# A change to a kernel

A Trainium2 kernel in Tile. Each change is traced through the code before it is run; then its result is given, and at the end why.

## The inputs

The reference program's inputs, by name, type and shape:

~~~text
x: float32 [3125, 256]
src: int32 [103125]
dst: int32 [103125]
edge_attr_16: float32 [103125, 16]
edge_attr_4: float32 [103125, 4]
L0_gnn_Wp: float32 [256, 256]
L0_gnn_a_src: float32 [1, 8, 32]
L0_gnn_a_trg: float32 [1, 8, 32]
L0_gnn_Wskip: float32 [256, 256]
L0_gnn_bias: float32 [256]
L0_mix_Wqkv: float32 [256, 768]
L0_mix_Wproj: float32 [256, 256]
L0_mix_bproj: float32 [256]
L0_mix_ln_g: float32 [256]
L0_mix_ln_b: float32 [256]
L0_mix_Wg1: float32 [256, 64]
L0_mix_bg1: float32 [64]
L0_mix_Wg2: float32 [64, 256]
L0_mix_bg2: float32 [256]
L0_ffn_gamma: float32 [256]
L0_ffn_beta: float32 [256]
L0_ffn_Wr: float32 [256, 8]
L0_ffn_br: float32 [8]
L0_ffn_W1: float32 [8, 256, 512]
L0_ffn_b1: float32 [8, 512]
L0_ffn_W2: float32 [8, 512, 256]
L0_ffn_b2: float32 [8, 256]
L1_gnn_W1: float32 [4, 64, 256]
L1_gnn_a1: float32 [4, 128]
L1_gnn_W2: float32 [256, 256]
L1_gnn_a2: float32 [512]
L1_mix_Wq: float32 [256, 256]
L1_mix_Wk: float32 [256, 256]
L1_mix_Wv: float32 [256, 256]
L1_mix_Wm: float32 [256, 256]
L1_mix_W1: float32 [512, 512]
L1_mix_W2: float32 [512, 256]
L1_mix_g1: float32 [256]
L1_mix_b1: float32 [256]
L1_mix_g2: float32 [256]
L1_mix_b2: float32 [256]
L1_ffn_sW1: float32 [256, 256]
L1_ffn_sb1: float32 [256]
L1_ffn_sW2: float32 [256, 128]
L1_ffn_sb2: float32 [128]
L1_ffn_sW3: float32 [128, 256]
L1_ffn_sb3: float32 [256]
L1_ffn_eW1: float32 [4, 256, 128]
L1_ffn_eb1: float32 [4, 128]
L1_ffn_eW2: float32 [4, 128, 64]
L1_ffn_eb2: float32 [4, 64]
L1_ffn_eW3: float32 [4, 64, 256]
L1_ffn_eb3: float32 [4, 256]
L1_ffn_gW: float32 [256, 4]
L1_ffn_gb: float32 [4]
L2_gnn_W: float32 [256, 256]
L2_gnn_att_src: float32 [4, 64]
L2_gnn_att_dst: float32 [4, 64]
L2_gnn_bias: float32 [256]
L2_gnn_gamma: float32 [256]
L2_gnn_beta: float32 [256]
L2_mix_Wq: float32 [256, 256]
L2_mix_Wkv: float32 [512, 256]
L2_mix_Wproj: float32 [256, 256]
L2_mix_bproj: float32 [256]
L2_ffn_Wr: float32 [256, 8]
L2_ffn_br: float32 [8]
L2_ffn_W1: float32 [8, 256, 256]
L2_ffn_b1: float32 [8, 256]
L2_ffn_g1: float32 [8, 256]
L2_ffn_be1: float32 [8, 256]
L2_ffn_m1: float32 [8, 256]
L2_ffn_v1: float32 [8, 256]
L2_ffn_W2: float32 [8, 256, 256]
L2_ffn_b2: float32 [8, 256]
L2_ffn_g2: float32 [8, 256]
L2_ffn_be2: float32 [8, 256]
L2_ffn_m2: float32 [8, 256]
L2_ffn_v2: float32 [8, 256]
L2_ffn_Wo: float32 [8, 256, 256]
L2_ffn_bo: float32 [8, 256]
L3_gnn_W_n: float32 [256, 256]
L3_gnn_attn_l: float32 [8, 32, 4]
L3_gnn_attn_r: float32 [8, 32, 4]
L3_gnn_attn_m: float32 [8, 16, 4]
L3_mix_kln_weight: float32 [8, 1, 32]
L3_mix_kln_bias: float32 [8, 1, 32]
L3_mix_vln_weight: float32 [8, 1, 32]
L3_mix_vln_bias: float32 [8, 1, 32]
L3_ffn_W1: float32 [256, 1024]
L3_ffn_b1: float32 [1024]
L3_ffn_Wg: float32 [1024, 8]
L3_ffn_bg: float32 [8]
L3_ffn_Wd: float32 [8, 1024, 256]
L3_ffn_bd: float32 [8, 256]
~~~

## The kernel

This version passes the check below. Parts that the changes do not touch are left out, as marked.

~~~python
from contextlib import ExitStack
import numpy as np
import concourse.bacc as bacc
import concourse.bass as bass
import concourse.tile as tile
from concourse import mybir
from concourse.bass_utils import run_bass_kernel_spmd
F32 = mybir.dt.float32
BF16 = mybir.dt.bfloat16
I32 = mybir.dt.int32
I16 = mybir.dt.int16
U8 = mybir.dt.uint8
AF = mybir.ActivationFunctionType
OP = mybir.AluOpType
AX = mybir.AxisListType
PSUM = bass.MemoryType.PSUM
DRAM = bass.MemoryType.DRAM
P = 128
N = 3125
TP = 125
NT = N // TP
C = 256
# ... lines 23 to 26 left out
NCH = NE // CH
HI = 25
ER = 16
BIG = 1e30
NED = 33 * N
NS = -(-N // P)
GN = 5
NG = N // GN
SEG = 256
ROW = 32
NR = EP // ROW
KEYS = HI * GN
PIECES0 = 93
SC = 8
NE2 = 808
# ... lines 42 to 51 stand in the diff
    return bass.AP(tensor=ap.tensor, offset=ap.offset + offset, ap=[list(d) for d in dims])
class Net:
    def __init__(self, ctx, tc, ins):
        self.tc, self.nc, self.ins = tc, tc.nc, ins
        self.ctx = ctx
        nc = self.nc
        self.const = ctx.enter_context(tc.tile_pool(name="const", bufs=1))
        self.dram = ctx.enter_context(tc.tile_pool(name="dram", bufs=1, space=DRAM))
        self.norms = ctx.enter_context(tc.tile_pool(name="norms", bufs=7))
        c = self.const
        d = c.tile([P, P], F32, name="freeminuspart")
        nc.gpsimd.iota(d, pattern=[[1, P]], base=0, channel_multiplier=-1, allow_small_or_imprecise_dtypes=True)
        self.ident = c.tile([P, P], F32, name="ident")
        nc.vector.tensor_scalar(self.ident, d, 0.0, None, op0=OP.is_equal)
        self.below = c.tile([P, P], F32, name="below")
        nc.vector.tensor_scalar(self.below, d, 0.0, None, op0=OP.is_lt)
        self.above = c.tile([P, P], F32, name="above")
        nc.vector.tensor_scalar(self.above, d, 0.0, None, op0=OP.is_gt)
# ... lines 70 to 77 left out
    def sort_edges(self):
# ... lines 79 to 81 left out
        with ExitStack() as s:
            c = s.enter_context(tc.tile_pool(name="sort", bufs=1))
            w = s.enter_context(tc.tile_pool(name="sortw", bufs=2))
            ps1 = s.enter_context(tc.tile_pool(name="sortp1", bufs=1, space=PSUM))
# ... lines 86 to 127 left out
            for i, a in enumerate((off, cnt)):
                p_t = ps.tile([HI, P], F32, name="p_em")
                nc.tensor.transpose(p_t, a, self.ident)
                a_t = w.tile([HI, P], F32, name="a_t")
                nc.vector.tensor_copy(a_t, p_t)
                nc.sync.dma_start(self.cnt_d[i].rearrange("(h l) -> h l", l=P), a_t)
            carried = off
            for k in range(NCH):
                cs = slice(k * CH, (k + 1) * CH)
                row = w.tile([P, CH * P], I32, name="row")
                nc.sync.dma_start(row, dview(ins["dst_row"], k * CH * P, [[0, P], [1, CH * P]]))
# ... lines 139 to 179 left out
                for j in range(CH):
                    st = nc.gpsimd.indirect_dma_start(
# ... lines 182 to 185 left out
    def graph(self):
# ... lines 187 to 189 left out
        self.same = c.tile([P, NE], F32, name="same")
# ... lines 191 to 198 left out
        with ExitStack() as s:
# ... lines 200 to 226 left out
            last = w.tile([TP, NT], F32, name="last_n")
# ... lines 228 to 254 left out
        for i, (t0, nt) in enumerate(groups):
# ... lines 256 to 286 left out
    def gnn_nodes(self, name, xT, H, EC):
        nc, tc = self.nc, self.tc
        D = C // H
        HW = H * (D + 1)
# ... lines 291 to 319 left out
        with tc.tile_pool(name="zero", bufs=1) as c:
# ... lines 321 to 329 left out
    def gnn_edges(self, name, H, EC, slope, masked=False):
        nc, tc = self.nc, self.tc
        D = C // H
        HW = H * (D + 1)
        W = HW + EC
# ... lines 335 to 429 left out
    def gnn_gather(self, att, sums, carry, H, eps=None, loop_slope=None):
        nc, tc = self.nc, self.tc
        D = C // H
        HW = H * (D + 1)
# ... lines 434 to 544 left out
        t0, nt = group
        mv = self.norms.tile([TP, 4, 2], F32, name="mv")
        for t in range(nt):
            st = self.norms.tile([TP, nc.vector.BN_STATS_DIM], F32, name="bn_st")
# ... lines 549 to 553 left out
        t0, nt = group
# ... lines 555 to 563 left out
        t0, nt = group
        mv = w.tile([TP, 4, 2], F32, name="mv")
        for t in range(nt):
            st = w.tile([TP, nc.vector.BN_STATS_DIM], F32, name="bn_st")
# ... lines 568 to 577 left out
        _, n, E = v.shape
# ... lines 579 to 586 left out
        at = pool.tile([TP, n], F32, name="at_" + tag)
# ... lines 588 to 592 left out
        _, n, E = v.shape
# ... lines 594 to 612 left out
        _, n, E = v.shape
# ... lines 614 to 621 left out
        _, n, E = p.shape
# ... lines 623 to 639 left out
        _, n, E = wf.shape
# ... lines 641 to 654 left out
        e = pool.tile(shape, F32, name="elu_e" + tag)
# ... lines 656 to 691 left out
            inv = c.tile([P, KC], F32, name="inv")
# ... lines 693 to 748 left out
            p = ps.tile([P, 4, P], F32, name="p_o").rearrange("p a b -> p (a b)")[:TP, :C]
# ... lines 750 to 770 left out
            c = s.enter_context(tc.tile_pool(name="f0", bufs=1))
# ... lines 772 to 793 left out
    def keys_values(self, c, w, x, xn, xT, wkv, work, add=lambda i: None):
# ... lines 795 to 797 left out
        with tc.tile_pool(name="la1", bufs=1, space=PSUM) as ps1, tc.tile_pool(name="la4", bufs=3, space=PSUM) as ps, \
# ... lines 799 to 846 left out
    def mix1(self, x, xn, xT, work=iter(()), results=None):
# ... lines 848 to 866 left out
            def finish(out, num, den, z):
                nc.vector.tensor_scalar(z, den, 1e-6, None, op0=OP.add)
                nc.vector.reciprocal(z, z)
                nc.vector.tensor_mul(out, num, z)
# ... lines 871 to 881 left out
                    p = ps.tile([TP, 2, C], F32, name="p_t")
# ... lines 883 to 891 left out
                    p = ps.tile([P, 512], F32, name="p_t")
# ... lines 893 to 904 left out
                    p = ps.tile([TP, 2, C], F32, name="p_t")
# ... lines 906 to 921 left out
    def elu(self, w, att, t0=0, nt=NT):
# ... lines 923 to 966 left out
            def turned(i):
                nt = GROUPS[i][1]
                p = ps.tile([P, 512], F32, name="p_tr")[:E + 1]
                for t in range(nt):
                    nc.tensor.transpose(p[:, t * TP:(t + 1) * TP], wfs[i][:, t, :], self.ident[:TP, :TP])
                wf = wr.tile([E + 1, 512], F32, name="wf_t")
                nc.scalar.activation(wf[:, :nt * TP], p[:, :nt * TP], AF.Copy)
                return wf
# ... lines 975 to 1015 left out
    def gnn2_out(self, x, xn, att, weights, t0=0, nt=NT):
# ... lines 1017 to 1033 left out
    def mix2(self, x, xn, xT, work=iter(())):
# ... lines 1035 to 1040 left out
            def finish(out, num, den, z):
                nc.vector.tensor_scalar(z, den, 1e-6, None, op0=OP.max)
                nc.vector.reciprocal(z, z)
                nc.vector.tensor_mul(out, num, z)
# ... lines 1045 to 1056 left out
                        p = ps.tile([TP, 2, C], F32, name="p_t")
# ... lines 1058 to 1068 left out
        g, be, m, var, b = (v[:, i] for i in range(5))
# ... lines 1070 to 1084 left out
        w1, w2, wo = ws
# ... lines 1086 to 1090 left out
        t0, nt = GROUPS[0]
        self.layernorm(xn, x, GROUPS[0])
        for k in range(KC):
            p = ps.tile([P, 4, TP], F32, name="p_o")
# ... lines 1095 to 1097 left out
    def ffn2(self, x, xn, xT, weights, tail=None, between=None):
        nc, tc = self.nc, self.tc
        E = 8
        with ExitStack() as s:
            w = s.enter_context(tc.tile_pool(name="f2w", bufs=2, reuse_waits="tile"))
            ws = s.enter_context(tc.tile_pool(name="f2r", bufs=3, reuse_waits="tile"))
            ps = s.enter_context(tc.tile_pool(name="f2p", bufs=2, space=PSUM, reuse_waits="tile"))
# ... lines 1105 to 1183 left out
    def mix3(self, w, ps, x, xn, xT, weights):
        nc = self.nc
        H, D = 8, 32
        kw, kb, vw, vb = weights
# ... lines 1188 to 1192 left out
        for t0, nt in GROUPS:
# ... lines 1194 to 1239 left out
        for t0 in range(0, NT, 2):
# ... lines 1241 to 1292 left out
        with self.tc.tile_pool(name="xt_p", bufs=4, space=PSUM) as ps:
            self.transposed(ps, xT, xn)
    def attend(self, name, xT, H, EC, slope, masked=False):
        self.gnn_nodes(name, xT, H, EC)
        return self.gnn_edges(name, H, EC, slope, masked)
class Dense(Net):
    def prepare(self, pool, xT):
# ... lines 1300 to 1302 left out
        with ExitStack() as s:
            w = s.enter_context(tc.tile_pool(name="prep", bufs=1))
            ps = s.enter_context(tc.tile_pool(name="prepp", bufs=2, space=PSUM))
            ps1 = s.enter_context(tc.tile_pool(name="prep1", bufs=1, space=PSUM))
# ... lines 1307 to 1314 left out
            at = w.tile([TP, GN], F32, name="at")
# ... lines 1316 to 1378 left out
            ends = w.tile([TP, 2, 16], F32, name="ends")
# ... lines 1380 to 1408 left out
    def begin(self, pool, x, xn, xT):
        nc, tc = self.nc, self.tc
        self.ctx_d = self.dram.tile([P, KC * (P + 1)], F32, name="ctx_d")
        with ExitStack() as s:
# ... lines 1413 to 1416 left out
            ps1 = s.enter_context(tc.tile_pool(name="c0c", bufs=1, space=PSUM))
# ... lines 1418 to 1444 left out
        room = (w.tile([TP, C + KC * (P + 1)], F32, name="ekv") if t % 2 else
                w.tile([P, KC, 512], F32, name="xnnT").rearrange("p k f -> p (k f)")[:TP])
# ... lines 1447 to 1457 left out
    def fold_pieces(self, c, w, ps, xT, fold):
        nc = self.nc
        with self.tc.tile_pool(name="foldp", bufs=1, space=PSUM) as ps1:
# ... lines 1461 to 1472 left out
        inv = c.tile([P, KC], F32, name="inv")
# ... lines 1474 to 1490 left out
    def counts(self, pieces, later):
# ... lines 1492 to 1494 left out
        B = 10
        with ExitStack() as s:
            c = s.enter_context(tc.tile_pool(name="cnt", bufs=1))
            w = s.enter_context(tc.tile_pool(name="cntw", bufs=2))
            wo = s.enter_context(tc.tile_pool(name="cnto", bufs=1))
            wf = s.enter_context(tc.tile_pool(name="cntf", bufs=1))
# ... lines 1501 to 1504 left out
            for i in range(2):
                seg.append(w.tile([P, P, 2 * B], BF16, name="oh_lo").rearrange("p a b -> p (a b)").bitcast(F32)[:TP].rearrange("p (g s) -> p g s", s=SEG))
# ... lines 1507 to 1528 left out
            for step, g0 in enumerate(order):
# ... lines 1530 to 1556 left out
                if at + n * GN == 250 or g0 + n == NG:
                    d0, nd = g0 * GN - at, at + n * GN
                    nc.sync.dma_start(self.count_d[:, :, d0:d0 + nd].rearrange("t p d -> p t d"), stage[:, :, :nd])
                    if far is not None:
                        f0 = FAR.index(d0 // 250) * 250
# ... lines 1562 to 1619 left out
    def nodes(self, c, name, H):
        HW = C + H
        return (c.tile([P, NS, HW + 31], F32, name="zs"), c.tile([P, NS, H], F32, name="bar"),
                self.dram.tile([H, N], F32, name="q_" + name))
    def logs(self, c, name, H):
        return c.tile([P, 2, NS, H], F32, name="log_s"), self.dram.tile([H, N], F32, name="log_" + name)
    def node_pieces(self, nodes, name, xT, H, slope, w, ps, logs=None):
        nc = self.nc
        zs, bar, q_d = nodes
        D = C // H
        HW = H * (D + 1)
        gw = self.gnn_weight(w, ps, name, H, "p_a")
        es = w.tile([P, NS, H], F32, name="es")
        nc.gpsimd.memset(es[:, NS - 1, :], 0.0)
        nc.gpsimd.memset(zs[:, NS - 1, :], 0.0)
        nc.gpsimd.memset(zs[:, :, HW:], 0.0)
        yield GROUPS[0][1]
        at = 0
        for t0, nt in GROUPS:
# ... lines 1639 to 1642 left out
            nc.scalar.activation(q, p, AF.Exp, scale=1.0 - slope)
            nc.sync.dma_start(q_d[:, cs], q)
            if logs:
                e = w.tile([P, KC, 512], F32, name="gate")[:H, 0, :nt * TP]
                nc.scalar.activation(e, p, AF.Copy)
                nc.sync.dma_start(logs[1][:, cs], e)
            yield t0 + nt
            while at < NS and min((at + 1) * P, N) <= (t0 + nt) * TP:
# ... lines 1651 to 1654 left out
                zh = zs[:n, t, :HW].rearrange("p (h d) -> p h d", h=H)
                nc.scalar.activation(zh[:, :, :D], p[:n, :C].rearrange("p (h d) -> p h d", h=H), AF.Copy)
                nc.vector.tensor_copy(es[:n, t, :], p[:n, C:])
                yield t0 + nt + (4 if at < NS and min((at + 1) * P, N) > (t0 + nt) * TP else 0)
        nc.scalar.activation(bar, es, AF.Exp, scale=slope - 1.0)
        if logs:
            nc.gpsimd.tensor_copy(logs[0][:, 0], es)
            nc.gpsimd.tensor_scalar(logs[0][:, 1], es, slope - 1.0, None, op0=OP.mult)
        nc.scalar.activation(es, es, AF.Exp)
        nc.vector.tensor_scalar(es, es, 2.0 ** -30, None, op0=OP.mult)
        yield
        for h in range(H):
            zh = zs[:, :, h * (D + 1):(h + 1) * (D + 1)]
            nc.vector.tensor_mul(zh[:, :, :D], zh[:, :, :D], es[:, :, h:h + 1].to_broadcast([P, NS, D]))
            nc.vector.tensor_copy(zh[:, :, D], es[:, :, h])
            if h % 2:
                yield
    def dense_nodes(self, c, name, xT, H, slope):
        nodes = self.nodes(c, name, H)
        with self.tc.tile_pool(name="dn", bufs=1) as w, self.tc.tile_pool(name="dnp", bufs=4, space=PSUM) as ps:
            for _ in self.node_pieces(nodes, name, xT, H, slope, w, ps):
                pass
        return nodes
    def beside(self, c, name, xT, H, slope, mix):
        nodes = self.nodes(c, name, H)
        with self.tc.tile_pool(name="dn", bufs=1) as w, self.tc.tile_pool(name="dnp", bufs=1, space=PSUM) as ps:
            work = self.node_pieces(nodes, name, xT, H, slope, w, ps)
            mix(work)
            for _ in work:
                pass
        return nodes
    def weigh(self, w, q, bar, a, n, K, width=875):
        pt = w.tile([P, width], F32, name="pt")
        self.nc.vector.scalar_tensor_tensor(pt[:K, :n], q, bar, a[:K, :n], op0=OP.max, op1=OP.mult)
        return pt
    def count_tile(self, w, t, d0, n, loops, width=875):
        nc = self.nc
        K = min(P, N - t * P)
        a = w.tile([P, width], U8, name="a")
        nc.sync.dma_start(a[:K, :n], self.count_d[t, :K, d0:d0 + n])
        if loops:
            lo, hi = max(t * P, d0), min(t * P + K, d0 + n)
            if lo < hi:
                nc.vector.tensor_add(a[:K, lo - d0:hi - d0], a[:K, lo - d0:hi - d0], self.ident[:K, lo - t * P:hi - t * P])
        return a, K
    def dense_pairs(self, att, nodes, then):
        nc, tc = self.nc, self.tc
        H, D = 8, 32
        W = D + 1
# ... lines 1704 to 1789 stand in the diff
                K = min(P, N - t * P)
                a = fars.pop(m)
# ... lines 1792 to 1798 stand in the diff
                    out.append(f)
# ... lines 1800 to 1843 stand in the diff
                    if n:
                        near_sums(n - 1)
# ... lines 1846 to 1851 stand in the diff
        W = D + 1
        zs, bar, q_d = nodes
        with ExitStack() as s:
            wq = s.enter_context(tc.tile_pool(name="daq", bufs=6))
            wa = s.enter_context(tc.tile_pool(name="daa", bufs=4))
            wp = s.enter_context(tc.tile_pool(name="dap", bufs=7))
            wo = s.enter_context(tc.tile_pool(name="dao", bufs=1))
            ps1 = s.enter_context(tc.tile_pool(name="dap1", bufs=1, space=PSUM))
            ps = s.enter_context(tc.tile_pool(name="dapp", bufs=2, space=PSUM))
            work = iter(())
            for t0, nt in ((0, 6), (6, 6), (12, 6), (18, 7)):
                d0, n = t0 * TP, nt * TP
                half = (nt + 1) // 2
                banks = [(0, half * TP), (half * TP, n)]
                qs = []
                for i in range(4):
                    qs.append(wq.tile([P, 875], F32, name="q_head"))
                    nc.scalar.dma_start(qs[i][:, :n], dview(q_d, i * N + d0, [[0, P], [1, n]]))
                acc = [ps1.tile([P, 2, 512], F32, name=f"acc{i}") for i in range(3)]
                with tc.manual_schedule(engines={mybir.EngineType.PE}):
                    for t in range(NS):
                        a, K = self.count_tile(wa, t, d0, n, loops)
                        pts = [self.weigh(wp, qs[i][:K, :n], bar[:K, t, i:i + 1], a, n, K) for i in range(4)]
                        st = dict(start=(t == 0), stop=(t == NS - 1))
                        for i0 in (0, 2):
                            for b, (b0, b1) in enumerate(banks):
                                for i in range(i0, i0 + 2):
                                    nc.tensor.matmul(acc[i // 2][64 * (i % 2):64 * (i % 2) + 64, b, :b1 - b0],
                                                     zs[:K, t, i * W:i * W + 64], pts[i][:K, b0:b1], **st)
                        for b, (b0, b1) in enumerate(banks):
                            for i in range(4):
                                z = i * W + D
                                nc.tensor.matmul(acc[2][32 * i:32 * i + 32, b, :b1 - b0],
                                                 zs[:K, t, z:z + 32], pts[i][:K, b0:b1], **st)
                        next(work, None)
                for _ in work:
                    pass
                os = []
                for i, p in enumerate(acc):
                    o = wo.tile([P, 2, 512], F32, name=f"o{i}")
                    for b, (b0, b1) in enumerate(banks):
                        nc.scalar.activation(o[:, b, :b1 - b0], p[:, b, :b1 - b0], AF.Copy)
                    os.append(o)
                if early and t0 + nt == NT:
                    early(ps)
                for t in range(nt):
                    b, at = divmod(t, half)
                    p = ps.tile([TP, 3, P], F32, name="p_o")
                    for i, o in enumerate(os):
                        nc.tensor.transpose(p[:, i, :], o[:, b, at * TP:(at + 1) * TP], self.ident)
                    inv = wo.tile([TP, 4], F32, name="inv")
                    v = p[:, :2, :].rearrange("p i (j d) -> p (i j) d", d=64)
                    den = p[:, 2, :].rearrange("p (i j) -> p i j", j=32)[:, :, 0]
                    nc.vector.tensor_scalar(inv, den, 1e-30, None, op0=OP.max)
                    nc.vector.reciprocal(inv, inv)
                    o = att[:, t0 + t, :].rearrange("p (h d) -> p h d", h=4)
                    nc.vector.tensor_mul(o, v, inv[:, :, None].to_broadcast([TP, 4, D]))
                work = then(t0, nt)
            if early:
                return work
            for _ in work:
                pass
    def dense_one(self, x, name, xT, slope):
        nc, tc = self.nc, self.tc
        with ExitStack() as s:
            c = s.enter_context(tc.tile_pool(name="da", bufs=1))
            zs, bar, q_d = self.dense_nodes(c, name, xT, 1, slope)
            q = c.tile([P, N], F32, name="q_all")
            nc.scalar.dma_start(q, dview(q_d, 0, [[0, P], [1, N]]))
            wa = s.enter_context(tc.tile_pool(name="daa", bufs=4))
            wp = s.enter_context(tc.tile_pool(name="dap", bufs=6))
            wo = s.enter_context(tc.tile_pool(name="dao", bufs=4))
            ps = s.enter_context(tc.tile_pool(name="dapp", bufs=2, space=PSUM))
            for t0, nt in GROUPS:
                d0, n = t0 * TP, nt * TP
                acc = [ps.tile([TP, C + 1], F32, name=f"acc{i}") for i in range(nt)]
                for t in range(NS):
                    a, K = self.count_tile(wa, t, d0, n, False)
                    pt = self.weigh(wp, q[:K, d0:d0 + n], bar[:K, t, :], a, n, K)
                    for i in range(nt):
                        nc.tensor.matmul(acc[i], pt[:K, i * TP:(i + 1) * TP], zs[:K, t, :C + 1],
                                         start=(t == 0), stop=(t == NS - 1))
                for i in range(nt):
                    inv = wo.tile([TP, 1], F32, name="inv")
                    nc.vector.tensor_scalar(inv, acc[i][:, C:], 1e-30, None, op0=OP.max)
                    nc.vector.reciprocal(inv, inv)
                    nc.vector.scalar_tensor_tensor(x[:, t0 + i, :], acc[i][:, :C], inv, x[:, t0 + i, :],
                                                   op0=OP.mult, op1=OP.add)
    def edge_weights(self, c):
        nc, ins = self.nc, self.ins
        EC = 32
# ... lines 1943 to 1949 left out
        with ExitStack() as s:
            w = s.enter_context(self.tc.tile_pool(name="egw", bufs=1, reuse_waits="tile"))
            ps = s.enter_context(self.tc.tile_pool(name="egp", bufs=1, space=PSUM, reuse_waits="tile"))
# ... lines 1953 to 1963 left out
    def edge_attention(self, x, xT, weights, pieces, then):
        nc, tc, ins = self.nc, self.tc, self.ins
        H, D, EC = 8, 32, 32
        HW = H * (D + 1)
        W = HW + EC
        src, dst, attn_m, gw, er, dst_d = weights
        table = self.dram.tile([N, W], F32, name="tab3")
        with ExitStack() as s:
            with ExitStack() as s2:
                wz = s2.enter_context(tc.tile_pool(name="eaz", bufs=1))
# ... lines 1974 to 1984 left out
            wz = s.enter_context(tc.tile_pool(name="eg", bufs=3))
# ... lines 1986 to 1989 left out
            ps3 = s.enter_context(tc.tile_pool(name="ep3", bufs=2, space=PSUM))
            near = ps.tile([P, 256], F32, name="near")
# ... lines 1992 to 2006 left out
            here = [[t for t in range(NT) if cols[t][0] < c0 + n and cols[t][1] > c0] for c0, n in steps]
            rows, efs, masks, zs, hots, ohs, terms, acc, done = ({} for _ in range(9))
# ... lines 2009 to 2016 left out
            def gather(i):
                c0, n = steps[i]
                zs[i] = wz.tile([P, SC, W], F32, name="z_edge")
# ... lines 2020 to 2032 left out
            def products(i):
                p_m = ps.tile([P, 2 * P], F32, name="p_m")
                for t in [None] + here[i]:
                    for q in range(4):
                        qs = slice(q * 256, (q + 1) * 256)
                        s = slice(32 * q, 32 * q + 32)
                        last = ([None] + [u for u in here[i] if strips(i, u)[0] <= q < strips(i, u)[1]])[-1]
                        if t is None:
                            nc.tensor.matmul(p_m[s, :], attn_m[32 * q:32 * q + 16, :], efs[i][32 * q:32 * q + 16, :],
                                             start=True, stop=(last is None))
                        elif strips(i, t)[0] <= q < strips(i, t)[1]:
                            nc.tensor.matmul(p_m[s, :], er[:, t, :], hots[i, t][:, qs], start=False, stop=(t == last))
                terms[i] = w.tile([P, 2 * P], F32, name="m_sb")
                nc.scalar.activation(terms[i], p_m, AF.Copy)
# ... lines 2047 to 2072 left out
            def sums(i):
                c0, n = steps[i]
                for t in here[i]:
                    a, b = max(cols[t][0], c0), min(cols[t][1], c0 + n)
                    if a == cols[t][0]:
                        acc[t] = ps3.tile([TP, HW], F32, name="p_acc")
# ... lines 2079 to 2085 left out
                        inv = w.tile([TP, H], F32, name="inv")
# ... lines 2087 to 2121 left out
    def route(self, c, one, nj):
        nc, tc = self.nc, self.tc
        _, T, E = one.shape
# ... lines 2125 to 2127 left out
        with ExitStack() as s:
# ... lines 2129 to 2180 left out
            p_n = ps.tile([P, 2, nj], F32, name="p_n")
# ... lines 2182 to 2222 left out
    def room3(self, xT):
        a, b = xT.rearrange("p k n -> p (k n)"), self.xn_all.rearrange("p t c -> p (t c)")
        Q = 8 * C
        parts = [a[:, i * Q:(i + 1) * Q] for i in range(3)] + [b[:, i * Q:(i + 1) * Q] for i in range(2)]
        norm = b[:TP, 2 * Q:2 * Q + 3 * C].rearrange("p (t c) -> p t c", c=C)
        turned = b[:, 2 * Q + 3 * C:2 * Q + 3 * C + KC * 3 * TP].rearrange("p (k n) -> p k n", k=KC)
# ... lines 2229 to 2237 left out
    def hidden3(self, w, ps, x, room, t0, nt, weights, ones, hid_d):
# ... lines 2239 to 2242 left out
        _, xn, xT = room
        mv = w.tile([TP, nt, 2], F32, name="mv")
        for t in range(nt):
            st = w.tile([TP, nc.vector.BN_STATS_DIM], F32, name="bn_st", bufs=2)
# ... lines 2247 to 2274 left out
        for t in range(nt):
            nc.tensor.transpose(p[:TP, t * E:(t + 1) * E], sc[:, t * TP:(t + 1) * TP], self.ident[:E, :E])
# ... lines 2277 to 2279 left out
        _, one = self.first_max(w, prob, "1")
# ... lines 2281 to 2286 left out
        for t in range(nt):
            for i in range(2):
                p = ps.tile([P, 512], F32, name="p_h")
                for f in range(4):
                    nc.tensor.transpose(p[:TP, f * P:(f + 1) * P], h[:, 4 * i + f, t * TP:(t + 1) * TP], self.ident)
                row = w.tile([P, 513], F32, name="hid_row", bufs=4)[:TP]
                nc.scalar.activation(row[:, :512], p[:TP], AF.Copy)
                if i:
                    nc.scalar.activation(row[:, 512:], share[:, t:t + 1], AF.Copy)
                self.part_dma(nc.scalar, hid_d[(t0 + t) * TP:(t0 + t + 1) * TP, i * 512:(i + 1) * 512 + i], row[:, :512 + i])
                yield
    def routed3(self, ones, hid_d, parts, out):
# ... lines 2299 to 2302 left out
        with ExitStack() as s:
# ... lines 2304 to 2306 left out
            for f in range(len(parts), F):
                wd.append(more[:, f - len(parts), :])
# ... lines 2309 to 2314 left out
            def rows(j):
# ... lines 2316 to 2319 left out
                for i in range(2):
                    p = ps.tile([P, 4, P], F32, name="p_t")
                    for f in range(4):
                        nc.tensor.transpose(p[:, f, :], hr[:, (4 * i + f) * P:(4 * i + f + 1) * P], self.ident)
                    if i:
                        nc.vector.tensor_copy(hts[j][:, 4:, :], p)
                    else:
                        nc.scalar.activation(hts[j][:, :4, :], p, AF.Copy)
            def products(j):
                mat[j] = nc.values_load(mats[0:1, j:j + 1], engines=(mybir.EngineType.PE, mybir.EngineType.DVE), min_val=0, max_val=(E - 1) * C)
                q = ps.tile([P, C], F32, name="p_q")
                self.mm(q, [(hts[j][:, f, :], wd[f][:, bass.ds(mat[j], C)]) for f in range(F)])
                y = w.tile([P, C], F32, name="y_tile")
                nc.vector.tensor_add(y, q, bd[:, bass.ds(mat[j], C)])
                nc.vector.scalar_tensor_tensor(y, y, hrs[j][:, HID:HID + 1], hrs[j][:, HID + 1:], op0=OP.mult, op1=OP.add)
                self.scatter(y_d, to, j, y, "y3")
            with tc.manual_schedule(engines={mybir.EngineType.PE, mybir.EngineType.DVE}):
                for j in range(NJ + 1):
                    if j < NJ:
                        rows(j)
                    if j:
                        products(j - 1)
            for i, q in enumerate((nc.sync, nc.scalar)):
# ... lines 2343 to 2345 left out
    def matrix_rows(self, pool, name):
        E, n = self.ins[name].shape
        t = pool.tile([P, E * n], F32, name="m_" + name)
        self.nc.scalar.dma_start(t, dview(self.ins[name], 0, [[0, P], [1, E * n]]))
        return t
    def gate0_weights(self, c, hold):
        E = 8
        return (self.weight(c, "L0_ffn_Wr"), self.row(c, "L0_ffn_br"), self.vec(c, "L0_ffn_gamma"), self.vec(c, "L0_ffn_beta"),
                c.tile([TP, 2, NT, E], BF16, name="one_e"), hold.tile([TP, 2, NT], F32, name="share"))
    def outputs0(self, w, ps, x, xn, xT, xn_d, skip, gate, t0, nt):
        nc = self.nc
        E = 8
        wskip, bias = skip
        wr, br, g, b, ones, share = gate
# ... lines 2360 to 2385 stand in the diff
        yield
        nc.vector.reciprocal(rstd[:, :nt], rstd[:, :nt])
        parts = [(a, min(4 if nt == 8 else 3, nt - a)) for a in range(0, nt, 4 if nt == 8 else 3)]
        for a, na in parts:
            for k in range(a, a + na):
                t = t0 + k
                nc.vector.tensor_scalar(xn[:, t, :], x[:, t, :], mv[:, k, 0:1], rstd[:, k:k + 1], op0=OP.subtract, op1=OP.mult)
            self.part_dma(nc.sync, xn_d.rearrange("(p t) f -> p t f", p=TP)[:, t0 + a:t0 + a + na, :], xn[:, t0 + a:t0 + a + na, :])
            yield
            for k in range(KC):
# ... lines 2396 to 2409 stand in the diff
        for i in range(2):
            m, one = self.first_max(w, v, "12"[i])
            tops.append(m)
            nc.vector.tensor_copy(ones[:, i, ts, :], one)
            yield
            if not i:
                nc.vector.scalar_tensor_tensor(v, one, -BIG, v, op0=OP.mult, op1=OP.add)
        m1, m2 = tops
        nc.vector.tensor_sub(m2, m2, m1)
        nc.scalar.activation(m2, m2, AF.Exp)
        yield
        yield
        nc.vector.tensor_scalar(m1, m2, 1.0, None, op0=OP.add)
        nc.vector.reciprocal(share[:, 0, ts], m1)
        nc.vector.tensor_mul(share[:, 1, ts], m2, share[:, 0, ts])
        yield
    def routed0_weights(self, c):
# ... lines 2427 to 2434 left out
        for i in range(2):
            nc.scalar.dma_start(b1[:, i], dview(ins["L0_ffn_b1"], i * C, [[0, P], [2 * C, E], [1, C]]))
# ... lines 2437 to 2439 left out
    def routed0(self, x, xn, xT, xn_d, gate, weights):
# ... lines 2441 to 2444 left out
        _, _, g, b, ones, share = gate
        w1, w2, b1, b2 = weights
        with ExitStack() as s:
# ... lines 2448 to 2458 left out
            def rows(j, k):
# ... lines 2460 to 2462 left out
                nc.tensor.transpose(pxs[j][:, k, :], xrs[j][:, k * P:(k + 1) * P], self.ident)
# ... lines 2464 to 2473 left out
            def turn(j):
                p = ps.tile([P, 4, P], F32, name="p_t")
                hv = hs[j].rearrange("p i f -> p (i f)")
                for f in range(4):
                    nc.tensor.transpose(p[:, f, :], hv[:, f * P:(f + 1) * P], self.ident)
# ... lines 2479 to 2509 left out
    def scatter(self, y_d, to, j, y, group):
        st = self.nc.gpsimd.indirect_dma_start(out=y_d, out_offset=bass.IndirectOffsetOnAxis(ap=to[:, j:j + 1], axis=0),
                                               in_=y, in_offset=None)
        self.tc.declare_no_dep(st.ins, group=group, reason="each place has a row of its own")
# ... lines 2514 to 2519 left out
        self.xn_all = pool.tile([P, NT, C], F32, name="xn")
        xn = self.xn_all[:TP]
        xT = pool.tile([P, KC, N], F32, name="xT")
        x_v = x_in.rearrange("(t p) c -> p t c", p=TP)
        for i, (t0, nt) in enumerate(((0, 4), (4, 4), (8, 8), (16, 9))):
# ... lines 2525 to 2533 left out
    def layers(self, x, xn, xT, out, late):
        nc, tc = self.nc, self.tc
        xn_d = self.dram.tile([N, C], F32, name="xn_d")
        with tc.tile_pool(name="hold", bufs=1) as hold:
            with tc.tile_pool(name="skip", bufs=1) as sp:
# ... lines 2539 to 2547 left out
                with tc.tile_pool(name="ffn0", bufs=1) as wp:
# ... lines 2549 to 2552 left out
        with tc.tile_pool(name="at_p", bufs=4, space=PSUM) as ps:
            self.transposed(ps, xT, xn)
        with tc.tile_pool(name="ffn1", bufs=1) as wp:
# ... lines 2556 to 2558 left out
        norms = self.ffn2_norms(late.enter_context(tc.tile_pool(name="bn2", bufs=1)))
        right = ExitStack()
        rp = right.enter_context(tc.tile_pool(name="att2", bufs=1, side="right"))
        att = rp.tile([TP, NT, C], F32, name="att")
        gw = self.gnn2_weights(rp)
        with tc.tile_pool(name="node2", bufs=1) as ap:
# ... lines 2565 to 2567 left out
        with tc.tile_pool(name="layer3", bufs=1) as lp:
            ones = lp.tile([TP, NT, 8], BF16, name="one_e")
            hid_d = self.dram.tile([N, HID + 1 + C], F32, name="hid_d")
            room = self.room3(xT)
            with tc.tile_pool(name="edges", bufs=1, reuse_waits="tile") as ep:
                rest = []
# ... lines 2574 to 2576 left out
                with tc.tile_pool(name="ffn2", bufs=1, reuse_waits="tile") as wp:
# ... lines 2578 to 2584 left out
    def general(self, x, xn, xT, out):
# ... lines 2586 to 2591 left out
        with tc.tile_pool(name="ffn0", bufs=1) as wp:
# ... lines 2593 to 2601 left out
        with tc.tile_pool(name="elu", bufs=2) as w:
            for _ in self.elu(w, xn):
                pass
        with tc.tile_pool(name="at_p", bufs=2, space=PSUM) as ps:
            self.transposed(ps, xT, xn)
        sums, carry = self.attend("g1b", xT, 1, 1, 0.01)
        with tc.tile_pool(name="ffn1", bufs=1) as wp:
# ... lines 2609 to 2615 left out
        with tc.tile_pool(name="ffn2", bufs=1, reuse_waits="tile") as wp:
            weights = self.ffn2_weights(wp, self.ffn2_norms(wp))
            with tc.tile_pool(name="att2", bufs=1) as ap:
                att = ap.tile([TP, NT, C], F32, name="att")
# ... lines 2620 to 2625 left out
        with tc.tile_pool(name="m3", bufs=2) as w, tc.tile_pool(name="m3p", bufs=3, space=PSUM) as ps:
            for _ in self.mix3(w, ps, x, xn, xT, self.mix3_weights(w)):
                pass
        with tc.tile_pool(name="ffn3", bufs=1) as wp:
# ... lines 2630 to 2633 left out
def head_blocks(a):
    H, D, T = a.shape
# ... lines 2636 to 2652 left out
    at = np.arange(NR)[:, None] * ROW + np.arange(SEG)[None]
# ... lines 2654 to 2692 left out
~~~

## The check

Each version is built for the chip and then run in the instruction-level simulator with its race detector on. The run must end, and the outputs must be finite and agree with the reference within bounds. A version can fail by a data race, a semaphore race, a deadlock, NaN or inf, wrong values, a read of memory that it has not written, or a refusal by the build. The simulator fills memory that was never written with NaN and refuses most reads of bytes that still belong to an earlier tile. Tile gives a tile its slot at its first write; tiles of one tag take their slots in the order in which the code first writes them, while other ready work may be reordered; a deadlock over slots is found when the kernel is built.

## Change 1, to the kernel above

~~~diff
--- before.py
+++ after.py
@@ -42,10 +42,10 @@
 MARGIN = 4
 HID = 1024
 ENDS = [(0, 3), (3, 3), (6, 3), (9, 3), (12, 3), (15, 3), (18, 3), (21, 2), (23, 2)]
-NEAR0 = ((16, 9), (8, 8))
-FAR0 = (0, 8)
-FAR = [0, 1, 2, 3]
-BLOCKS = [0, 8, 1, 9, 2, 10, 3, 11, 12, 4, 5, 6, 7]
+NEAR0 = (0, 8)
+FAR0 = (16, 9)
+FAR = [8, 9, 10, 11, 12]
+BLOCKS = [8, 0, 9, 1, 10, 2, 11, 3, 12, 4, 5, 6, 7]
 BEFORE = 4
 GROUPS = [(0, 4), (4, 4), (8, 4), (12, 4), (16, 3), (19, 3), (22, 3)]
 def dview(ap, offset, dims):
@@ -1704,86 +1704,84 @@
         zs, bar, q_d, log_s, log_d = nodes
         ENGINES = {mybir.EngineType.PE, mybir.EngineType.DVE, mybir.EngineType.Activation, mybir.EngineType.Pool, mybir.EngineType.SP}
         with ExitStack() as s:
-            wq = s.enter_context(tc.tile_pool(name="daq", bufs=3))
-            wa = s.enter_context(tc.tile_pool(name="daa", bufs=4))
-            wp = s.enter_context(tc.tile_pool(name="dap", bufs=4))
-            wo = s.enter_context(tc.tile_pool(name="dao", bufs=2))
-            we = s.enter_context(tc.tile_pool(name="dae", bufs=2))
-            ps_n = s.enter_context(tc.tile_pool(name="dapn", bufs=3, space=PSUM))
-            ps_f = s.enter_context(tc.tile_pool(name="dapf", bufs=2, space=PSUM))
-            ps_t = s.enter_context(tc.tile_pool(name="dapt", bufs=1, space=PSUM))
-            ps = s.enter_context(tc.tile_pool(name="dapp", bufs=2, space=PSUM))
+            def room(name, bufs, **kw):
+                return s.enter_context(tc.tile_pool(name=name, bufs=bufs, reuse_waits="tile", **kw))
+            wq, wa, wp, wo, we = room("daq", 2), room("daa", 5), room("dap", 5), room("dao", 2), room("dae", 2)
+            in_loop = s.enter_context(ExitStack())
+            ps_q, ps_n, ps_f, ps_t = (in_loop.enter_context(tc.tile_pool(name=n, bufs=bufs, space=PSUM, reuse_waits="tile"))
+                                      for n, bufs in (("dapq", 1), ("dapn", 2), ("dapf", 3), ("dapt", 1)))
             turns, ends = [], []
+            M = 4
+            holds = []
             def piece():
-                for todo in (turns, ends):
+                for todo in (*holds, turns, ends):
                     while todo:
                         try:
-                            return next(todo[0])
+                            holds[:] = [todo] if next(todo[0]) else []
+                            return
                         except StopIteration:
                             todo.pop(0)
-            def split(nt):
-                k = 3 if nt == 9 else 4
-                return [(a, k) for a in range(0, nt, k)]
-            def products(accs, ps, name, t0, nt, h0, t, K, pts):
-                for b, (a, k) in enumerate(split(nt)):
-                    if t == 0:
-                        accs.append(ps.tile([P, 512], F32, name=name))
-                    for i in range(2):
-                        z = (h0 + i) * W
-                        nc.tensor.matmul(accs[b][64 * i:64 * i + 64, :k * TP], zs[:K, t, z:z + 64], pts[i][:K, a * TP:(a + k) * TP],
-                                         start=(t == 0), stop=(t == NS - 1))
-            def finish(accs, t0, nt, h0):
-                os = []
-                for acc, (a, k) in zip(accs, split(nt)):
-                    os.append(wo.tile([P, 4 * TP], F32, name="o", bufs=4))
-                    nc.scalar.activation(os[-1][:, :k * TP], acc[:, :k * TP], AF.Copy)
-                def rest():
+            def turned(o, k, wait, write):
+                for _ in range(wait):
                     yield
-                    yield
-                    for o, (a, k) in zip(os, split(nt)):
-                        p = ps_t.tile([P, 4, P], F32, name="p_t")[:TP]
-                        for j in range(k):
-                            nc.tensor.transpose(p[:, j, :], o[:, j * TP:(j + 1) * TP], self.ident)
-                        yield
-                        v = p[:, :k].rearrange("p t (j d) -> p t j d", d=64)
-                        inv = wo.tile([TP, 4, 2], F32, name="inv")[:, :k]
-                        nc.vector.tensor_scalar(inv, v[:, :, :, D], 1e-30, None, op0=OP.max)
-                        nc.vector.reciprocal(inv, inv)
-                        nc.vector.tensor_mul(att[:, t0 + a:t0 + a + k, h0 * D:(h0 + 2) * D].rearrange("p t (j d) -> p t j d", d=D),
-                                             v[:, :, :, :D], inv[:, :, :, None].to_broadcast([TP, k, 2, D]))
-                        yield
-                turns.append(rest())
-                if h0 + 2 == H:
-                    ends.append(then(we, ps, t0, nt))
-            def near_rows(u, i):
-                (t0, nt), h0 = near[u]
-                qs[u, i] = wq.tile([P, 9 * TP], F32, name="q_head")[:, :nt * TP]
-                nc.sync.dma_start(qs[u, i], dview(q_d, (h0 + i) * N + t0 * TP, [[0, P], [1, nt * TP]]))
+                p = ps_t.tile([P, 4, P], F32, name="p_o")[:TP]
+                for j in range(k):
+                    nc.tensor.transpose(p[:, j, :], o[:, j * TP:(j + 1) * TP], self.ident)
+                yield True
+                v = p[:, :k].rearrange("p t (j d) -> p t j d", d=64)
+                inv = wo.tile([TP, 4, 2], F32, name="inv")[:, :k]
+                nc.vector.tensor_scalar(inv, v[:, :, :, D], 1e-30, None, op0=OP.max)
+                nc.vector.reciprocal(inv, inv)
+                nc.vector.tensor_mul(write, v[:, :, :, :D], inv[:, :, :, None].to_broadcast([TP, k, 2, D]))
+                yield
+            def evict(acc, n):
+                o = wo.tile([P, M * TP], F32, name="o", bufs=4)
+                nc.scalar.activation(o[:, :n], acc[:, :n], AF.Copy)
+                return o
+            n0, nn = NEAR0
+            nq = nn * TP
+            def near_rows(u):
+                c, h = near[u]
+                qs[u] = wq.tile([P, nq], F32, name="q_head")
+                nc.sync.dma_start(qs[u], dview(q_d, h * N + c * TP, [[0, P], [1, nq]]))
             def near_counts(n):
-                (t0, nt), _ = near[n // NS]
-                counts[n] = self.count_tile(wa, n % NS, t0 * TP, nt * TP, False, 9 * TP)
+                c, _ = near[n // NS]
+                counts[n] = self.count_tile(wa, n % NS, c * TP, nq, False, nq)
             def near_weigh(n):
                 u, t = divmod(n, NS)
-                (_, nt), h0 = near[u]
+                h = near[u][1]
                 a, K = counts.pop(n)
-                pts[n] = [self.weigh(wp, qs[u, i][:K], bar[:K, t, h0 + i:h0 + i + 1], a, nt * TP, K, width=9 * TP) for i in range(2)]
+                pt = pts[n] = wp.tile([P, 2, M * TP], F32, name="pt")
+                q = qs[u].rearrange("p (j n) -> p j n", j=2) if t == 0 else here[u][:, :, :M * TP]
+                nc.vector.scalar_tensor_tensor(pt[:K], q[:K], bar[:K, t, h:h + 1], a[:K].rearrange("p (j n) -> p j n", j=2),
+                                               op0=OP.max, op1=OP.mult)
+                if t == 0:
+                    here[u] = ps_q.tile([P, 2, 512], F32, name="q_here")
+                    nc.scalar.activation(here[u][:, :, :M * TP], q, AF.Copy)
             def near_sums(n):
                 u, t = divmod(n, NS)
-                (t0, nt), h0 = near[u]
+                c, h = near[u]
+                K = min(P, N - t * P)
                 if t == 0:
-                    accs[u] = []
-                products(accs[u], ps_n, "p_n", t0, nt, h0, t, min(P, N - t * P), pts.pop(n))
+                    accs[u] = ps_n.tile([P, 512], F32, name="p_n")
+                pt = pts.pop(n)
+                for j in range(2):
+                    nc.tensor.matmul(accs[u][64 * j:64 * j + 64, :M * TP], zs[:K, t, h * W:h * W + 64], pt[:K, j, :],
+                                     start=(t == 0), stop=(t == NS - 1))
                 if t == NS - 1:
-                    finish(accs.pop(u), t0, nt, h0)
+                    o = evict(accs.pop(u), M * TP)
+                    turns.append(turned(o, M, 4, att[:, c:c + nn, h * D:(h + 1) * D].rearrange("p (j t) d -> p t j d", j=2)))
+                    if h == H - 1 and c == n0:
+                        ends.append(then(we, ps_t, c, nn))
             f0, nf = FAR0
-            nq = nf * TP
+            nr = nf * TP
             def far_rows(u, i):
-                logs[u, i] = wq.tile([P, nq], F32, name="q_log")
-                nc.sync.dma_start(logs[u, i], dview(log_d, (2 * u + i) * N + f0 * TP, [[0, P], [1, nq]]))
+                logs[u, i] = wq.tile([P, nr], F32, name="q_log")
+                nc.sync.dma_start(logs[u, i], dview(log_d, (2 * u + i) * N + f0 * TP, [[0, P], [1, nr]]))
             def far_counts(m):
                 t = m % NS
                 K = min(P, N - t * P)
-                fars[m] = wa.tile([P, nq], BF16, name="a_far", bufs=3)
+                fars[m] = wa.tile([P, nr], BF16, name="a_far", bufs=3)
                 nc.sync.dma_start(fars[m][:K], self.far_d[t, :K, :])
             def far_weigh(m):
                 u, t = divmod(m, NS)
@@ -1792,7 +1790,7 @@
                 out = []
                 for i in range(2):
                     h = slice(2 * u + i, 2 * u + i + 1)
-                    f = wp.tile([P, nq], F32, name="pt_far")
+                    f = wp.tile([P, nr], F32, name="pt_far", bufs=4)
                     nc.scalar.activation(f[:K], logs[u, i][:K], AF.Relu, bias=log_s[:K, 0, t, h])
                     nc.scalar.activation(f[:K], f[:K], AF.Exp, bias=log_s[:K, 1, t, h], scale=1.0 - 0.2)
                     nc.gpsimd.tensor_tensor(f[:K], f[:K], a[:K], OP.mult)
@@ -1800,44 +1798,51 @@
                 far_pts[m] = out
             def far_sums(m):
                 u, t = divmod(m, NS)
+                K = min(P, N - t * P)
+                fs = far_pts.pop(m)
+                n = 3 * TP
                 if t == 0:
-                    far_accs[u] = []
-                products(far_accs[u], ps_f, "p_f", f0, nf, 2 * u, t, min(P, N - t * P), far_pts.pop(m))
+                    far_accs[u] = [ps_f.tile([P, 512], F32, name="p_f") for _ in range(3)]
+                for b in range(3):
+                    for i in range(2):
+                        z = (2 * u + i) * W
+                        nc.tensor.matmul(far_accs[u][b][64 * i:64 * i + 64, :n], zs[:K, t, z:z + 64], fs[i][:K, b * n:(b + 1) * n],
+                                         start=(t == 0), stop=(t == NS - 1))
                 if t == NS - 1:
-                    finish(far_accs.pop(u), f0, nf, 2 * u)
-            near = [(c, h0) for c in NEAR0 for h0 in range(0, H, 2)]
+                    for b, acc in enumerate(far_accs.pop(u)):
+                        c = f0 + 3 * b
+                        turns.append(turned(evict(acc, n), 3, 4 if b == 0 else 0,
+                                            att[:, c:c + 3, 2 * u * D:(2 * u + 2) * D].rearrange("p t (j d) -> p t j d", d=D)))
+            near = [(c, h) for c in (n0, n0 + nn) for h in range(H)]
             NN, NF = len(near) * NS, H // 2 * NS
-            qs, counts, pts, accs, logs, fars, far_pts, far_accs = ({} for _ in range(8))
+            qs, counts, pts, here, accs, logs, fars, far_pts, far_accs = ({} for _ in range(9))
             with tc.manual_schedule(engines=ENGINES):
-                near_rows(0, 0)
+                near_rows(0)
                 near_counts(0)
-                near_rows(0, 1)
                 for i in range(2):
                     far_rows(0, i)
                 for m in range(2):
                     far_counts(m)
-                for n in range(1, 3):
+                for n in range(1, 4):
                     near_counts(n)
                 m = 0
                 for n in range(NN + 1):
                     if n < NN:
                         u, t = divmod(n, NS)
                         near_weigh(n)
-                        if n + 3 < NN:
-                            near_counts(n + 3)
-                        if t in (12, NS - 1) and u + 1 < len(near):
-                            near_rows(u + 1, int(t > 12))
-                    if m <= NF and 9 * n >= 16 * m:
+                        if n + 4 < NN:
+                            near_counts(n + 4)
+                        if t == 2 and u + 1 < len(near):
+                            near_rows(u + 1)
+                    if m <= NF and n >= 4 * m:
                         if m < NF:
                             far_weigh(m)
                             if m + 2 < NF:
                                 far_counts(m + 2)
                             v, k = divmod(m, NS)
-                            if v + 1 < H // 2:
-                                if k == 12:
-                                    far_rows(v + 1, 0)
-                                if k == NS - 1:
-                                    far_rows(v + 1, 1)
+                            if k == NS - 1 and v + 1 < H // 2:
+                                for i in range(2):
+                                    far_rows(v + 1, i)
                         if m:
                             far_sums(m - 1)
                         m += 1
@@ -1846,6 +1851,11 @@
                     piece()
                 while turns or ends:
                     piece()
+                in_loop.close()
+                last = s.enter_context(tc.tile_pool(name="dapl", bufs=8, space=PSUM, reuse_waits="tile"))
+                ends = [then(we, last, n0 + nn, nn), then(we, last, *FAR0)]
+                while ends:
+                    ends = [e for e in ends if next(e, self) is not self]
     def dense(self, att, nodes, then, loops=False, early=None):
         nc, tc = self.nc, self.tc
         H, D = 4, 64
@@ -2360,26 +2370,27 @@
         ts = slice(t0, t0 + nt)
         mv = w.tile([TP, 9, 2], F32, name="mv")
         ys, es = {}, {}
-        for k in range(nt + 4):
-            if k >= 4:
-                t = t0 + k - 4
-                nc.vector.scalar_tensor_tensor(xn[:, t, :], es.pop(k - 4), 1.0, xn[:, t, :], op0=OP.min, op1=OP.add)
-                nc.vector.scalar_tensor_tensor(x[:, t, :], xn[:, t, :], -1.0, x[:, t, :], op0=OP.add, op1=OP.add)
-                st = self.norms.tile([TP, nc.vector.BN_STATS_DIM], F32, name="bn_st")
-                nc.vector.bn_stats(st, x[:, t, :])
-                nc.vector.bn_aggr(mv[:, k - 4, :], st)
-            if 2 <= k < nt + 2:
-                t = t0 + k - 2
-                es[k - 2] = w.tile([TP, C], F32, name="elu_e", bufs=3)
-                nc.scalar.activation(es[k - 2], xn[:, t, :], AF.Exp)
-                nc.scalar.activation(xn[:, t, :], xn[:, t, :], AF.Relu)
-            if 1 <= k < nt + 1:
-                t = t0 + k - 1
-                nc.vector.tensor_add(xn[:, t, :], xn[:, t, :], ys.pop(k - 1))
+        for k in range(nt + 3):
             if k < nt:
                 t = t0 + k
                 ys[k] = ps.tile([P, 512], F32, name="p_o")[:TP, :C]
                 self.mm(ys[k], [(xT[:, i, t * TP:(t + 1) * TP], wskip[:, i, :]) for i in range(KC)] + [(self.ones[:1, :TP], bias)])
+            if k >= 3:
+                t = t0 + k - 3
+                nc.vector.scalar_tensor_tensor(xn[:, t, :], es.pop(k - 3), 1.0, xn[:, t, :], op0=OP.min, op1=OP.add)
+                nc.vector.scalar_tensor_tensor(x[:, t, :], xn[:, t, :], -1.0, x[:, t, :], op0=OP.add, op1=OP.add)
+                st = self.norms.tile([TP, nc.vector.BN_STATS_DIM], F32, name="bn_st")
+                nc.vector.bn_stats(st, x[:, t, :])
+                nc.vector.bn_aggr(mv[:, k - 3, :], st)
+            yield k < nt
+            if k < nt:
+                t = t0 + k
+                nc.vector.tensor_add(xn[:, t, :], xn[:, t, :], ys.pop(k))
+            if 1 <= k < nt + 1:
+                t = t0 + k - 1
+                es[k - 1] = w.tile([TP, C], F32, name="elu_e", bufs=3)
+                nc.scalar.activation(es[k - 1], xn[:, t, :], AF.Exp)
+                nc.scalar.activation(xn[:, t, :], xn[:, t, :], AF.Relu)
             yield
         rstd = w.tile([TP, 9], F32, name="rstd")
         nc.scalar.activation(rstd[:, :nt], mv[:, :nt, 1], AF.Sqrt, bias=self.eps10[:TP], scale=1.0 + 1e-5)
@@ -2396,14 +2407,14 @@
                 p = ps.tile([P, 512], F32, name="p_o")
                 for t in range(na):
                     nc.tensor.transpose(p[:, t * TP:(t + 1) * TP], xn[:, t0 + a + t, k * P:(k + 1) * P], self.ident[:TP, :TP])
-                yield
+                yield True
                 nc.vector.tensor_scalar(xT[:, k, (t0 + a) * TP:(t0 + a + na) * TP], p[:, :na * TP], g[:, k:k + 1], b[:, k:k + 1],
                                         op0=OP.mult, op1=OP.add)
-        yield
+                yield
         p = ps.tile([P, 512], F32, name="p_o")[:TP, :nt * E].rearrange("p (t e) -> p t e", e=E)
         for t in range(nt):
             self.mm(p[:, t, :], [(xT[:, k, (t0 + t) * TP:(t0 + t + 1) * TP], wr[:, k, :]) for k in range(KC)])
-        yield
+        yield True
         v = w.tile([TP, 9, E], F32, name="score", bufs=1)[:, :nt, :]
         nc.vector.tensor_add(v, p, br[:, None, :].to_broadcast([TP, nt, E]))
         tops = []
~~~

### Trace

1. Hunks in order.
- Constants: `NEAR0=(0, 8)`, `FAR0=(16, 9)`, `FAR` = blocks 8..12, and a new `BLOCKS` order.
- Pools: `daq` 2, `daa` 5, `dap` 5, `dao` 2, `dae` 2. PSUM has `dapq` 1, `dapn` 2, `dapf` 3, `dapt` 1 in a nested stack, then `dapl` 8.
- `piece` gains `holds`. `turned`/`evict` replace `finish`, with tag `p_o` in `ps_t`.
- Near path: one head per unit, two column halves, and `q_here` in PSUM.
- Far path: width 1125, three accumulators, `pt_far` bufs 4, and a step every 4 near steps.
- Tail: two `then` generators run interleaved on `last`.
- `outputs0`: loop `nt + 3`, reordered stages, `yield True` where a PSUM tile is live.

2. PSUM space. `q_here` is [P, 2, 512] F32 = 4096 B = 2 banks. `p_n` takes 2, `p_f` 3 and `p_o` 1. The sum is 8 banks, exactly full. `last` opens only after `in_loop.close()`, and 8 one-bank slots fit.

3. SBUF, per partition. Old: q 3·4500 + 3·4000, a 4·1125, a_far 3·2000, pt 4·4500, pt_far 4·4000 = 70000 B. New: 2·4000 + 2·4500 + 5·1000 + 3·2250 + 5·4000 + 4·4500 = 66750 B. It shrinks.

4. Column coverage. Near chunks start at 0 and 8, 8 tiles each, and far is 16..24, so all 25 tiles are covered. Near units are (c, h), 16 of them: NN = 400. NF = 4·25 = 100. With `n >= 4 * m`, m = 100 is reached at n = 400, the last trip of `range(NN + 1)`, where `far_sums(99)` and `near_sums(399)` both run. Nothing is left unsummed.

5. Are the near halves laid out rightly? `pt[:K, j, :]` holds columns j·500..j·500+499 and lands on PSUM partitions 64j.. . After the transpose, `v[p, t, j, d]` is tile c + 4j + t. The write view `"p (j t) d -> p t j d"` with j=2 names the same tile. Both sides are [125, 4, 2, 32]. Stationary columns for h = 7 are 231..294, inside 264 + 31 = 295. A 500-column fp32 output fits one bank. The two `start` flags clear different quadrants (0-63 and 64-127), which the Trainium skill's PSUM page treats as independent.

6. Far: 3 tiles per accumulator, n = 375, `fs[i][:K, b * n:(b + 1) * n]` reaches 1125. The write to `att[:, c:c + 3, ...]` as p t (j d) matches [125, 3, 2, 32]. Correct.

7. `q_here`: at t = 0 the weigh reads `qs[u]` itself, and ACT then writes `here[u]` over all 128 partitions and 2·500 columns. At t = 1..24 DVE reads `here[u][:, :, :500]`, all written. The operands of `scalar_tensor_tensor` are one PSUM tensor, one SBUF u8 tensor and an SBUF pointer scalar, so only one tensor comes from PSUM. The slot's next writer comes at t = 0 of u+1, after the weigh of t = 24 in code, so it can be released. ACT writes fp32, legal. The write covers two banks in one instruction; the skill states no one-bank limit for ScalarE, only for matmul.

8. Slots in the loop. `a`: 0..3 up front, then n+4 after the weigh of n: 5 at most. `pt`: n and n-1 live, 5 slots. `pt_far`: 2 for m, 2 for m-1, 4 slots. `a_far`: 3. `q_head`: u+1 is loaded at t = 2, when `qs[u]` has had its last reader. `q_log`: both loads come after the weigh of k = 24, the last reader, and are needed one far step later. None waits on later code.

9. `o` has 4 slots. At n = 100 `far_sums(24)` evicts 3 and `near_sums(99)` evicts 1: 4. The previous near `o` (n = 75) needed 6 pieces, finished by about n = 80. The four need 6+2+2+6 = 16 pieces, done near n = 115, before n = 125. The same pattern recurs at 200, 300 and 400.

10. Can two generators fight for the single `p_o` slot in `ps_t`? `turned` yields True after its transposes, so `holds = [turns]` and the next piece resumes that generator, whose DVE reads are then traced. In `outputs0`, `yield k < nt` is True just after the mm into `ys[k]`, and the add follows. `yield True` stands after the transposes and after the score mm, with the read next. Every plain `yield` comes with no live `p_o`. This needs `then` to pass the yielded values on. Its definition lies in left-out lines.

11. Order of `then` for chunk 0: appended at near_sums(199), n = 200, behind turns that are served first, so all heads of tiles 0..7 are divided before it begins. About 40 pieces fit before n = 400.

12. `outputs0` indices. k = 3 pops es[0], set at k = 1. k = nt + 2 pops es[nt-1], set at k = nt. `ys[k]` is popped in its own trip. ELU reads xn after its Relu and the tile's exp, as before. mv is full before the Sqrt.

13. The tail interleaves A (tiles 8..15) and B (16..24). `elu_e` has 3 slots, while each generator keeps two alive. First writes run A0, B0, A1, B1. B1's exp needs A0's slot, released by DVE in A's first half of k = 3, which is later in the code. Is that a cycle? On DVE, only B's add for tile 2 stands between, which needs PE only. The stt on A0 needs exp and Relu of A0, both ahead of exp B1 on ACT. PE needs nothing from B1, as its `last` slots number 8. So DVE reaches the release with ACT held, and exp B1 follows.

14. Middle trip: exp B(k-1) waits for stt A(k-2) in A's first half of k+1, whose input exp A(k-2) precedes on ACT. Last: at k = 9 exp B8 finds B6's slot free. No cycle, as long as `manual_schedule` fixes order per engine; the `engines=` set, elsewhere only PE, reads that way.

15. Other shared tags in `we`: `mv` and `rstd` have 2 slots for 2 generators. `score` has 1: A takes it at resumption 35 and is done with it by 36, while B takes it at 42. The maxima of A end at 39. No conflict.

16. Far counts in DRAM: `FAR.index(12) * 250` = 1000, plus the 125 columns of the short block = 1125 = nr. The allocation of `far_d` and the copy's width are in left-out lines. Nothing printed shows them at odds with 1125.

17. Weighing. The riskiest new access is the 3-slot `elu_e` under two interleaved generators; it closes because `nc.vector.scalar_tensor_tensor(xn[:, t, :], es.pop(k - 3), ...)` depends on nothing behind the held ACT instruction. The single `p_o` slot is closed by `holds[:] = [todo] if next(todo[0]) else []`. Residual risk sits in a build-time slot deadlock and in the unseen `far_d` and `then`. The forecast is a pass.

Verdict before the run: it passes the check (chance of passing: 72 in 100).

### Result

The version passed the check. It also gave the right result on a Trainium2 chip.

## Why change 1 passed

A near version deadlocked:

~~~text
DeadlockException: Deadlock detected!
Tile p_o_6239 (needed by I-6240, InstMatmult from kernel.py::1727) is waiting for a slot of tag 'p_o' (without tag= or offset=, a tile's tag is its name) of pool 'dapt' (bufs=1); all of that tag's slots are held by p_o_6177.
Tile a_6266 (needed by I-6267, InstDMACopy from kernel.py::1694) is waiting for a slot of tag 'a' (without tag= or offset=, a tile's tag is its name) of pool 'daa' (bufs=5); all of that tag's slots are held by a_6205, a_6213, a_6235, a_6246, a_6256.
If the tiles on a line above must be live at the same time, raise bufs= for their tag or give some of them another tag.
  line 2697, in kernel: with tile.TileContext(nc) as tc:
~~~

From that version to this one:

~~~diff
--- before.py
+++ after.py
@@ -1713,9 +1713,11 @@
             turns, ends = [], []
             M = 4
+            holds = []
             def piece():
-                for todo in (turns, ends):
+                for todo in (*holds, turns, ends):
                     while todo:
                         try:
-                            return next(todo[0])
+                            holds[:] = [todo] if next(todo[0]) else []
+                            return
                         except StopIteration:
                             todo.pop(0)
@@ -1726,5 +1728,5 @@
                 for j in range(k):
                     nc.tensor.transpose(p[:, j, :], o[:, j * TP:(j + 1) * TP], self.ident)
-                yield
+                yield True
                 v = p[:, :k].rearrange("p t (j d) -> p t j d", d=64)
                 inv = wo.tile([TP, 4, 2], F32, name="inv")[:, :k]
@@ -1854,5 +1856,5 @@
                 ends = [then(we, last, n0 + nn, nn), then(we, last, *FAR0)]
                 while ends:
-                    ends = [e for e in ends if next(e, 0) != 0]
+                    ends = [e for e in ends if next(e, self) is not self]
     def dense(self, att, nodes, then, loops=False, early=None):
         nc, tc = self.nc, self.tc
@@ -2381,5 +2383,5 @@
                 nc.vector.bn_stats(st, x[:, t, :])
                 nc.vector.bn_aggr(mv[:, k - 3, :], st)
-            yield
+            yield k < nt
             if k < nt:
                 t = t0 + k
@@ -2406,5 +2408,5 @@
                 for t in range(na):
                     nc.tensor.transpose(p[:, t * TP:(t + 1) * TP], xn[:, t0 + a + t, k * P:(k + 1) * P], self.ident[:TP, :TP])
-                yield
+                yield True
                 nc.vector.tensor_scalar(xT[:, k, (t0 + a) * TP:(t0 + a + na) * TP], p[:, :na * TP], g[:, k:k + 1], b[:, k:k + 1],
                                         op0=OP.mult, op1=OP.add)
@@ -2413,5 +2415,5 @@
         for t in range(nt):
             self.mm(p[:, t, :], [(xT[:, k, (t0 + t) * TP:(t0 + t + 1) * TP], wr[:, k, :]) for k in range(KC)])
-        yield
+        yield True
         v = w.tile([TP, 9, E], F32, name="score", bufs=1)[:, :nt, :]
         nc.vector.tensor_add(v, p, br[:, None, :].to_broadcast([TP, nt, E]))
~~~

The easiest place to break is tag `p_o` of pool `dapt`, with one slot. Both `turned` and the chunk generator `then(we, ps_t, c, nn)` write it, and both pause between the PE writes and the reads that free it. `holds[:] = [todo] if next(todo[0]) else []` with `for todo in (*holds, turns, ends)` resumes the generator that reported a live tile, so its reads are traced before another tile is asked for.

The near version had only `for todo in (turns, ends)` and plain yields. A new entry in `turns` could overtake a half-done chunk generator. Its message fits: the waiting `InstMatmult` I-6240 is the transpose in `turned`, and `p_o_6177` holds the only slot, likely a `ps.tile` of the chunk generator. Its reader is then traced behind I-6240 under `manual_schedule`. The line on `a_6266` is likely a consequence.

By count, if the unprinted wrapper adds no yields, the chunk generator runs in trips 216 to 224. Its ninth pause follows the product of its fifth tile, just before trip 225 appends a new turn. `yield k < nt` marks that pause.

`next(e, self) is not self` belongs to the change: with `next(e, 0) != 0`, a yielded False would drop a generator early. The deciding rule, one slot and no release until the reads, comes from the message and the code.

The trace in hindsight. The forecast was right. Step 10 decided it: it asked about two generators on one `p_o` slot and closed with the `holds` line. Step 17 nevertheless ranked `elu_e` as riskier; the near run failed on `p_o`.

Step 11 gives no count for "About 40 pieces fit before n = 400". Trips 200 to 399 give 200 pieces; turns take 16 + 7·6 + 10 = 68, leaving about 132.

Step 14 is false: "elsewhere only PE". `routed3` prints `engines={mybir.EngineType.PE, mybir.EngineType.DVE}`.

Steps 10 and 15 rest on the left-out `then` wrapper, step 16 on the left-out `far_d`, and step 14 on a guess about `manual_schedule`. The pass settles the doubts over build-time slots and over `far_d` for this input.

To carry over. When generators interleaved under a manual schedule share a one-slot PSUM tag, list every yield between a tile's write and its last read, and check that the dispatcher resumes that same generator before any other asks for the tag. If yields then carry values, check that the end-of-generator sentinel cannot equal one.
